# A change to a kernel

A Trainium2 kernel in raw Bass. Each change is traced through the code before it is run; then its result is given, and at the end why.

## The inputs

From the reference program:

~~~python
kernel_name = 'mk_adaln_d1_jaxref_r4_ba4b26'
_drawn_inputs = setup_inputs
def setup_inputs(seed: int=0):
    np.random.seed(seed)
    _w = jnp.asarray
    def _L0_attn_setup():
        import jax, jax.numpy as jnp
        import numpy as np
        NUM_HEADS = 16
        key = jax.random.key(seed)
        k1, k2, k3, k4 = jax.random.split(key, 4)
        B, N, D = (4, 512, 256)
        inputs = jax.random.normal(k1, (B, N, D), dtype=jnp.float32)
        w_in = jax.random.normal(k2, (3 * D, D), dtype=jnp.float32) * D ** (-0.5)
        w_out = jax.random.normal(k3, (D, D), dtype=jnp.float32) * D ** (-0.5)
        b_out = jax.random.normal(k4, (D,), dtype=jnp.float32) * 0.02
        return {'inputs': inputs, 'w_in': w_in, 'w_out': w_out, 'b_out': b_out}
    _L0_attn_in = _L0_attn_setup()
    def _L0_ffn_setup():
        import jax, jax.numpy as jnp
        import numpy as np
        DIM = 256
        def _reference_tuple_inner(x, W_r, W_k, W_v, mu_r, mu_k):
            B, T, C = x.shape
            x_prev = jnp.concatenate([jnp.zeros((B, 1, C), x.dtype), x[:, :-1, :]], axis=1)
            xr = mu_r * x + (1.0 - mu_r) * x_prev
            xk = mu_k * x + (1.0 - mu_k) * x_prev
            r = jax.nn.sigmoid(jnp.einsum('btc,dc->btd', xr, W_r))
            k = jnp.einsum('btc,dc->btd', xk, W_k)
            k_act = jnp.square(jax.nn.relu(k))
            out = r * jnp.einsum('btc,dc->btd', k_act, W_v)
            new_state = x[:, -1, :]
            return (out, new_state)
        key = jax.random.key(seed)
        ks = jax.random.split(key, 6)
        B, T, C = (8, 512, DIM)
        x = jax.random.normal(ks[0], (B, T, C), dtype=jnp.float32)
        s = 1.0 / np.sqrt(C)
        W_r = jax.random.uniform(ks[1], (C, C), jnp.float32, -s, s)
        W_k = jax.random.uniform(ks[2], (C, C), jnp.float32, -s, s)
        W_v = jax.random.uniform(ks[3], (C, C), jnp.float32, -s, s)
        mu_r = jax.random.uniform(ks[4], (C,), jnp.float32)
        mu_k = jax.random.uniform(ks[5], (C,), jnp.float32)
        return {'x': x, 'W_r': W_r, 'W_k': W_k, 'W_v': W_v, 'mu_r': mu_r, 'mu_k': mu_k}
    _L0_ffn_in = _L0_ffn_setup()
    _L0_c = _w((lambda *s: np.random.randn(*s).astype(np.float32) * 0.05)(8, 256))
    _L0_wmod = _w((lambda *s: np.random.randn(*s).astype(np.float32) * 0.05)(256, 6 * 256) * 256 ** (-0.5))
    _d = {'L0_attn_inputs': _L0_attn_in['inputs'], 'L0_attn_w_in': _L0_attn_in['w_in'], 'L0_attn_w_out': _L0_attn_in['w_out'], 'L0_attn_b_out': _L0_attn_in['b_out'], 'L0_ffn_W_r': _L0_ffn_in['W_r'], 'L0_ffn_W_k': _L0_ffn_in['W_k'], 'L0_ffn_W_v': _L0_ffn_in['W_v'], 'L0_ffn_mu_r': _L0_ffn_in['mu_r'], 'L0_ffn_mu_k': _L0_ffn_in['mu_k'], 'L0_c': _L0_c, 'L0_wmod': _L0_wmod}
    _x0 = _d['L0_attn_inputs']
    _d['L0_attn_inputs'] = jax.random.normal(jax.random.fold_in(jax.random.key(seed), 1), (8, 1024, 256), dtype=_x0.dtype)
    del _x0
    return _d
def setup_inputs(seed=0):
    import zlib
    import numpy as np
    out = dict(_drawn_inputs(seed))
    spreads = {}
    factors = {'L0_attn_b_out': 25.454,
     'L0_ffn_W_r': 8.0,
     'L0_ffn_W_k': 3.02,
     'L0_ffn_W_v': 2.769,
     'L0_ffn_mu_r': 8.0,
     'L0_ffn_mu_k': 5.006}
    for name, (base, spread) in spreads.items():
        noise = np.random.default_rng([zlib.crc32(name.encode()), seed]).standard_normal(out[name].shape)
        drawn = base * np.exp(spread * noise) if base else spread * noise
        out[name] = jnp.asarray(drawn.astype(out[name].dtype))
    for name, factor in factors.items():
        out[name] = (out[name] * factor).astype(out[name].dtype)
    return out
~~~

## The kernel

This version passes the check below. Parts that the changes do not touch are left out, as marked.

~~~python
from contextlib import ExitStack
import concourse.bass as bass
from concourse import mybir
F32 = mybir.dt.float32
F32R = mybir.dt.float32r
BF16 = mybir.dt.bfloat16
I32 = mybir.dt.int32
ALU = mybir.AluOpType
ACT = mybir.ActivationFunctionType
AX_X = mybir.AxisListType.X
P = 128
B, N, D, H = 8, 1024, 256, 16
HD = D // H
KC = D // P
NT = N // P
G = 4
HALF = 512
QT = 256
STEPS = 12
# ... lines 20 to 27 left out
COL_STEPS = [(P * j, HALF, j) for j in range(4)] + [(max(HALF, P * j), N, j) for j in range(NT)]
DIAGONAL = [t for t, (q0, _, j) in enumerate(COL_STEPS) if q0 == P * j]
COL_HEADS = [{1: 4, 2: 2, 3: 1, 4: 1}[(q1 - q0) // P] for q0, q1, _ in COL_STEPS]
COL_FIRST = [sum(G // n for n in COL_HEADS[:t]) for t in range(STEPS + 1)]
COLS = COL_FIRST[STEPS]
MT0_AFTER = 3
def row_units():
    units = []
    for i in range(NT):
        spans = [(0, P * (i + 1))] if i < 4 else [(0, HALF), (HALF, P * (i + 1))]
        for second, (k0, k1) in enumerate(spans):
            width = k1 - k0
            heads = min(G, HALF // width)
            heads = 1 if heads == 3 else heads
            units += [(i, range(h, h + heads), k0, k1, second) for h in range(0, G, heads)]
    return units
ROW_UNITS = row_units()
FIRST_HALF = sum(1 for u in ROW_UNITS if u[0] < 4)
MT0 = FIRST_HALF + MT0_AFTER
ORDER = ROW_UNITS[:MT0] + ["mt0"] + ROW_UNITS[MT0:]
MT1 = len(ORDER)
# ... lines 49 to 57 stand in the diff
W_ALL = 3584
def build(nc, x, w_in_t, w_out_t, b_out, w_r_t, w_k_t, w_v_t, mu_r, mu_k, c_t, wmod, out):
    x_tiles = x.rearrange("b (t p) c -> b p t c", p=P)
    out_tiles = out.rearrange("b (t p) c -> b p t c", p=P)
    def wait(eng, sem, value):
        if not (isinstance(value, int) and value <= 0):
            eng.wait_ge(sem, value)
    with ExitStack() as ctx:
# ... lines 66 to 72 left out
        def wait_apart(eng, name, semaphore, value):
            if not (isinstance(value, int) and value <= 0):
                eng.wait_ge(semaphore, value)
                eng.sem_inc(passed[name], 1)
# ... lines 77 to 79 left out
        dense_ps = ps("dense_ps", [P, 2, QT])
        dense_flat = dense_ps[:].rearrange("p a n -> p (a n)")
        w_hi = sb("w_hi", [P, W_ALL], F32R)
        w_lo = sb("w_lo", [P, W_ALL], F32R)
# ... lines 84 to 92 left out
        gates_att = sb("gates_att", [P, 2, D])
# ... lines 94 to 110 left out
        att_n = sb("att_n", [P, KC, N])
        o_hi = sb("o_hi", [P, KC, QT], F32R)
        o_lo = sb("o_lo", [P, KC, QT], F32R)
        xa = sb("xa", [P, NT, D])
        stats_a = sb("stats_a", [P, 2, 6])
        mv_a = sb("mv_a", [P, 2, 2])
        var_a = sb("var_a", [P, 2])
        rstd_a = sb("rstd_a", [P, 2])
        xn_a = sb("xn_a", [P, 2, D])
        h_full = sb("h_full", [P, KC, QT])
        h_hi = sb("h_hi", [P, KC, N], F32R)
        h_lo = sb("h_lo", [P, KC, N], F32R)
        xq = [sb(f"xq{i}", [P, 2, D]) for i in range(2)]
        gated = sb("gated", [P, 2, D])
        mix_out = sb("mix_out", [P, 2, D])
        stats_c = sb("stats_c", [P, 2, 6])
        mv_c = sb("mv_c", [P, 2, 2])
        var_c = sb("var_c", [P, 2])
        rstd_c = sb("rstd_c", [P, 2])
        xn_c = sb("xn_c", [P, 2, D])
        h2 = [sb(f"h2_{i}", [P, KC, 1 + QT]) for i in range(2)]
        h2_diff = sb("h2_diff", [P, KC, QT])
        mixed = sb("mixed", [P, 2, KC, QT])
        mix_hi = sb("mix_hi", [P, 2, KC, QT], F32R)
        mix_lo = sb("mix_lo", [P, 2, KC, QT], F32R)
        recept = sb("recept", [P, 2, D])
        k_relu = sb("k_relu", [P, KC, QT])
        k_sq = sb("k_sq", [P, KC, QT])
        k_hi = sb("k_hi", [P, KC, QT], F32R)
        k_lo = sb("k_lo", [P, KC, QT], F32R)
        xq_tail = [weights[:, 0, i, :].rearrange("p (a d) -> p a d", a=2) for i in range(4)]
        gate_rows = nc.dram_tensor("gate_rows", (B, 3 * D), F32, kind="Internal").ap()
        recip_rows = [nc.dram_tensor(f"recip_rows{i}", (H, HALF), F32, kind="Internal").ap() for i in range(2)]
# ... lines 144 to 171 left out
        att_done = sem("att_done")
        xa_in = sem("xa_in")
        mod_a_done = sem("mod_a_done")
        stats_a_done = sem("stats_a_done")
        mv_a_done = sem("mv_a_done")
        var_a_done = sem("var_a_done")
        rstd_a_done = sem("rstd_a_done")
        xn_a_done = sem("xn_a_done")
        kinds = ("transposed", "qk", "v") + BACK_UNITS
        ready = {k: sem(f"ready_{k}") for k in kinds}
        free = {k: sem(f"free_{k}") for k in kinds}
# ... lines 183 to 193 left out
        o_hi_done = sem("o_hi_done")
        o_lo_done = sem("o_lo_done")
        x1_done = sem("x1_done")
        stats_c_done = sem("stats_c_done")
        mv_c_done = sem("mv_c_done")
        var_c_done = sem("var_c_done")
        rstd_c_done = sem("rstd_c_done")
        xn_c_done = sem("xn_c_done")
        prev_col_done = sem("prev_col_done")
        diff_done = sem("diff_done")
        mixed_done = sem("mixed_done")
        mix_hi_done = sem("mix_hi_done")
# ... lines 206 to 210 left out
        out_done = sem("out_done")
# ... lines 212 to 228 left out
        def has_rows(kind, s):
            return fronts(kind) if s == G - 1 else attends(kind)
# ... lines 231 to 240 left out
        def timeline(b, kind):
            if kind == "drain":
                for t in range((G - 1) * TAIL_LAG + BACK_END):
                    at = [(b - 1, G - 1, t + STEPS)] + [(b, s, t - TAIL_LAG * s) for s in range(G)]
                    yield 0, t, [(bb, s, u) for bb, s, u in at if 0 <= u < BACK_END]
                return
            for s in range(G):
                for t in range(STEPS):
                    at = []
# ... lines 250 to 267 left out
        def quarters(b, s):
            return b * G + (s - G)
# ... lines 270 to 284 left out
        def back_unit(bb, s, u):
            for name, step in BACK_STEPS.items():
                if u == step:
                    return name, quarters(bb, s) + 1
            return None
        def dense_units(b, kind):
            units = []
            for s, t, at in timeline(b, kind):
                f = front_unit(b, kind, s, t)
                if f:
                    units.append((s, t, f[0], f[2]))
                for item in at:
                    u = back_unit(*item)
                    if u:
# ... lines 299 to 310 stand in the diff
        @block.sync
        def _(sp):
            for ap, at, n in ((w_in_t[:, 0:512], W_QK, 512), (w_in_t[:, 512:768], W_V, 256), (w_out_t, W_O, 256),
                              (w_r_t, W_R, 256), (w_k_t, W_K, 256), (w_v_t, W_F, 256)):
                sp.dma_start(w_raw[:, at:at + KC * n].rearrange("p (k n) -> p k n", k=KC),
                             ap.rearrange("(k p) n -> p k n", p=P)).then_inc(w_loaded, 16)
            sp.dma_start(wmod_sb, wmod.rearrange("(k p) n -> p k n", p=P)).then_inc(small_loaded, 16)
            sp.dma_start(c_sb.rearrange("p (k b) -> p k b", k=KC),
# ... lines 319 to 324 left out
            sp.dma_start(xa[:], x_tiles[0:1]).then_inc(xa_in, 16)
# ... lines 326 to 329 left out
            def hold(semaphore, value):
                wait_apart(sp, "sp", semaphore, value)
            def fill_stacks(b, s, half, sides):
# ... lines 333 to 336 left out
                cols = slice(HALF * half, HALF * (half + 1))
                for side in sides:
                    stack, parts, which = ((q_stack, q_parts, Q_PARTS), (k_stack, k_parts, K_PARTS))[side]
                    for r, part in enumerate(which):
                        sp.dma_start(stack[buf][HD * r:HD * (r + 1), :, cols],
                                     parts[part][lo:lo + 64, cols]).then_inc(stack_filled[buf][half], 16)
            def place_values(b, s, half):
                hold(val_copied, b * (2 * G) + (2 * s + half + 1))
                cols = slice(HALF * half, HALF * (half + 1))
# ... lines 346 to 349 left out
            def spread_recips(b, half):
# ... lines 351 to 355 left out
                for c in range(KC):
                    rows = recip_rows[half][8 * c:8 * c + 1, :]
# ... lines 358 to 425 left out
        def _(pool):
# ... lines 427 to 450 left out
            def front(b, kind, s, t):
                unit = front_unit(b, kind, s, t - 1)
                if unit and unit[0] == "qk":
                    _, k, count = unit
                    side = (q_parts, k_parts)[k % 2]
                    cols = slice(HALF * (k % 4 // 2), HALF * (k % 4 // 2 + 1))
                    wait_apart(pool, "pool", free["qk"], count)
                    nc.gpsimd.tensor_copy(side[1][:, cols], qk_rest[:]).then_inc(part2_done, 1)
                    pool.wait_ge(part2_done, count)
                    nc.gpsimd.tensor_tensor(side[2][:, cols], qk_rest[:], side[1][:, cols],
                                            ALU.subtract).then_inc(parts_done, 1)
                if unit and unit[0] == "transposed":
                    _, k, count = unit
                    cols = slice(QT * k, QT * (k + 1))
                    pool.wait_ge(free["transposed"], count)
                    nc.gpsimd.tensor_tensor(h_lo[:, :, cols], h_full[:], h_hi[:, :, cols].bitcast(F32),
                                            ALU.subtract).then_inc(h_lo_done, 1)
                if s == 1 and fronts(kind) and t + 2 in T_STEPS:
                    k = T_STEPS.index(t + 2)
                    rstd(var_a, mv_a, rstd_a, mv_a_done, var_a_done, rstd_a_done, b * 4 + (4 + k + 1))
            def back(b, s, u):
                q = quarters(b, s)
                tail = isinstance(b, int) and b == B
                xr = residual(b, s)
                if u == 1:
# ... lines 476 to 480 left out
                        pool.wait_ge(gates_att_in, b * 16)
                    gb = gates_att[:, 1:2, :].broadcast_to([P, 2, D])
                    nc.gpsimd.tensor_tensor(xr, xr, gb, ALU.add).then_inc(xb_done, 1)
                    pool.wait_ge(o_hi_done, q + 1)
                    nc.gpsimd.tensor_tensor(o_lo[:], att_n[:, :, QT * s:QT * (s + 1)], o_hi[:].bitcast(F32),
# ... lines 486 to 494 stand in the diff
                        nc.gpsimd.tensor_copy(now[:, :, 0:1], before[:, :, QT:QT + 1]).then_inc(prev_col_done, 1)
                    pool.wait_ge(prev_col_done, q + 1)
# ... lines 497 to 509 stand in the diff
                if u == 14:
                    if s == 0:
                        pool.wait_ge(gates_mix_in, b * 16)
                    pool.wait_ge(free["value"], q + 1)
                    gh = gates_mix[:].rearrange("p (a n) -> p a n", a=1).broadcast_to([P, 2, D])
                    nc.gpsimd.tensor_tensor(mix_out[:], mix_out[:], gh, ALU.mult).then_inc(scaled_done, 1)
                    pool.wait_ge(scaled_done, q + 1)
                    nc.gpsimd.tensor_tensor(xr, xr, mix_out[:], ALU.add).then_inc(out_done, 1)
                    pool.wait_ge(out_done, q + 1)
                    nc.gpsimd.dma_start(out_tiles[bass.ds(b - 1, 1), :, 2 * s:2 * s + 2, :], xr
# ... lines 520 to 529 left out
        def _(act):
            act.wait_ge(w_loaded, 96)
            nc.scalar.activation(w_hi[:], w_raw, ACT.Copy).then_inc(w_hi_done, 1)
# ... lines 533 to 535 left out
            def exps(b, s, t, c):
                q0, q1, _ = COL_STEPS[t]
# ... lines 538 to 540 left out
                if h == 0:
                    wait(act, val_done, val_index(b, s, t) - 1)
                bank, _ = bank_of(COLS * s + c, COLS * G)
# ... lines 544 to 546 left out
            def copy_values(b, s, half):
                act.wait_ge(val_done, val_index(b, s, 12 if half else 4))
                wait(act, att_placed[half], (b * G + s) * 32)
                nc.scalar.activation(val_out[half][:], val_ps[:], ACT.Copy).then_inc(val_copied, 1)
            def front(b, kind, s, t):
                unit = front_unit(b, kind, s, t)
                if not unit:
                    return
                name, k, count = unit
                act.wait_ge(ready[name], count)
                if name == "v":
                    if k == 0:
                        wait(act, val_done, val_index(b, 0, 0))
                    nc.scalar.activation(v_ones[:, 2 * k:2 * k + 2, :, :, 0],
                                         dense_ps[:].rearrange("p a (h d) -> p a h d", h=H), ACT.Copy
                                         ).then_inc(free["v"], 1)
                if name == "qk":
                    if k % 4 == 0:
                        for i in range(2):
                            for half in range(2):
                                wait(act, stack_filled[i][half], (b * 2 + (1 if s == 0 else 2)) * FILL)
                    side, half = (q_parts, k_parts)[k % 2], k % 4 // 2
                    nc.scalar.activation(side[0][:, HALF * half:HALF * (half + 1)], dense_flat, ACT.Copy
                                         ).then_inc(part1_done, 1)
                if name == "transposed":
                    if k == 0:
                        act.wait_ge(mod_a_done, b + 2)
                    wait(act, h_lo_done, count - 1)
                    for c in range(KC):
                        nc.scalar.activation(h_full[:, c, :], dense_ps[:, c, :], ACT.Identity,
                                             bias=mod_front[:, c:c + 1], scale=mod_front[:, 2 + c:3 + c])
                    for c in range(KC):
                        last = nc.scalar.activation(h_hi[:, c, QT * k:QT * (k + 1)], dense_ps[:, c, :],
# ... lines 580 to 592 stand in the diff
                    for c in range(KC):
# ... lines 594 to 611 stand in the diff
                    nc.scalar.activation(k_hi[:], k_relu[:], ACT.Square).then_inc(k_hi_done, 1)
# ... lines 613 to 618 stand in the diff
                        back(*item)
                    for c in units[len(units) // 2:]:
                        exps(b, s, t, c)
                    if t == 0 and has_late(kind, s):
                        copy_values(*((b - 1, G - 1) if s == 0 else (b, s - 1)), 1)
                    if t == 4 and attends(kind):
                        copy_values(b, s, 0)
                    front(b, kind, s, t)
            pipeline(nc.scalar, body)
        @block.vector
        def _(dve):
# ... lines 630 to 632 left out
            nc.vector.tensor_tensor(w_lo[:], w_raw, w_hi[:].bitcast(F32), ALU.subtract).then_inc(setup_done, 1)
            dve.wait_ge(tanh_done, 1)
            nc.vector.scalar_tensor_tensor(c_silu, c_tanh, 1.0, c_sb, ALU.add, ALU.mult).then_inc(setup_chain, 1)
            dve.wait_ge(setup_chain, 1)
            nc.vector.tensor_scalar(c_silu, c_silu, 0.5, None, ALU.mult).then_inc(silu_done, 1)
# ... lines 638 to 648 left out
            nc.vector.tensor_scalar(gate_abs, gate_val, -1.0, None, ALU.mult).then_inc(setup_chain, 1)
            nc.vector.tensor_scalar(gate_sgn, gate_val, 0.0, 2.0, ALU.is_ge, ALU.mult).then_inc(setup_chain, 1)
# ... lines 651 to 665 left out
            def maximum(b, s, u):
                at = unit_index(b, s, u)
                bank = row_ps[bank_of(UNITS * ((s + 1) % G) + u, UNITS * G)[0]]
                dve.wait_ge(rows_ready, at + 1)
                if u == MT1 or ORDER[u] == "mt0":
                    half = int(u == MT1)
                    wait(dve, max_placed[half], (b * G + (s + 1)) * 48)
                    nc.vector.tensor_copy(max_rows[half][:], bank[:].bitcast(BF16)[0:3 * G, 0:HALF]
                                          ).then_inc(max_done, 1)
                    return
                i, heads, k0, k1, second = ORDER[u]
                dest = (max_b[:, i - 4] if second else max_a[:, i])[:, heads[0]:heads[-1] + 1]
                nc.vector.reduce_max(dest, bank[:, 0:len(heads) * (k1 - k0)].rearrange(
                    "p (h k) -> p h k", h=len(heads)), AX_X).then_inc(max_done, 1)
                if u == FIRST_HALF - 1:
                    split_max(b, s, 0, at + 1)
                if u == MT1 - 1:
                    split_max(b, s, 1, at + 1)
            def split_max(b, s, half, upto):
                chain = b * (7 * G) + (7 * (s + 1) + 3 * half)
                dve.wait_ge(max_done, upto)
                src = max_a[:, 4 * half:4 * half + 4]
                parts = max_parts[half]
                if half:
                    nc.vector.tensor_tensor(src, src, max_b[:], ALU.max).then_inc(max_chain, 1)
                    chain = chain + 1
                    dve.wait_ge(max_chain, chain)
                nc.vector.tensor_scalar(parts[:, :, 0:G], src, -1.0, None, ALU.mult).then_inc(max_chain, 1)
                dve.wait_ge(max_chain, chain + 1)
                nc.vector.scalar_tensor_tensor(max_rest[:], src, -1.0, parts[:, :, 0:G], ALU.mult,
                                               ALU.subtract).then_inc(max_chain, 1)
                dve.wait_ge(max_chain, chain + 2)
                nc.vector.tensor_copy(parts[:, :, G:2 * G], max_rest[:]).then_inc(max_chain, 1)
                dve.wait_ge(max_chain, chain + 3)
# ... lines 700 to 718 stand in the diff
                if t == 0:
                    nc.vector.tensor_copy(mod_front[:], mod_t[:, bass.ds(b * 8 + 8, 4)]).then_inc(mod_a_done, 1)
# ... lines 721 to 734 stand in the diff
                    _, k, count = unit
                    side, half = (q_parts, k_parts)[k % 2], k % 4 // 2
                    dve.wait_ge(part1_done, count)
                    wait(dve, parts_done, count - 1)
                    nc.vector.tensor_tensor(qk_rest[:], dense_flat,
                                            side[0][:, HALF * half:HALF * (half + 1)],
                                            ALU.subtract).then_inc(free["qk"], 1)
# ... lines 742 to 747 stand in the diff
                if u == 0 and s < 2:
                    dve.wait_ge(recip_in[s], b * 32)
                    wait(dve, o_lo_done, quarters(b, 0) - (2 if s == 0 else 0))
# ... lines 751 to 800 stand in the diff
                        reciprocals(b - 1, 1)
            pipeline(nc.vector, body)
        @block.tensor
        def _(pe):
            pe.wait_ge(silu_done, 1)
            silu = c_silu.rearrange("p (k b) -> p k b", k=KC)
            for i, col in enumerate((0, P, D, D + P, 3 * D, 3 * D + P, 4 * D, 4 * D + P)):
                for c in range(KC):
                    nc.tensor.matmul(col_ps[0][:, B * i:B * (i + 1)], wmod_sb[:, c, col:col + P], silu[:, c, :],
                                     start=(c == 0), stop=(c == KC - 1))
# ... lines 811 to 817 left out
            def score_columns(b, s, t, c):
                q0, q1, j = COL_STEPS[t]
                n = COL_HEADS[t]
                if c in (0, COL_FIRST[4]):
                    pe.wait_ge(max_placed[t // 4], b * (48 * G) + 48 * (s + 1))
                bank, ago = bank_of(COLS * s + c, COLS * G)
                wait(pe, exp_done, exp_index(b, s, c) + (1 - ago))
                for i in range(n):
                    h = (c - COL_FIRST[t]) * n + i
                    last = nc.tensor.matmul(col_ps[bank][:, i * (q1 - q0):(i + 1) * (q1 - q0)],
                                            k_stack[s % 2][:, h, P * j:P * (j + 1)],
                                            q_stack[s % 2][:, h, q0:q1], start=(i == 0), stop=(i == n - 1),
                                            skip_group_check=True)
                last.then_inc(cols_ready, 1)
            def row_unit(b, s, u):
                at = unit_index(b, s, u)
                number, ago = bank_of(UNITS * ((s + 1) % G) + u, UNITS * G)
                bank = row_ps[number]
                if u in (0, FIRST_HALF):
                    pe.wait_ge(stack_filled[(s + 1) % 2][int(u > 0)], (b * 2 + ((s + 1) // 2 + 1)) * FILL)
                wait(pe, max_done, at + (1 - ago))
                if u == MT1 or ORDER[u] == "mt0":
                    half = int(u == MT1)
                    pe.wait_ge(max_split, b * (2 * G) + (2 * (s + 1) + half + 1))
                    for i in range(4):
                        last = nc.tensor.transpose(bank[:].bitcast(BF16)[0:3 * G, P * i:P * (i + 1)],
                                                   max_parts[half][:, i, :], ident_bf[:])
                    last.then_inc(rows_ready, 1)
                    return
                i, heads, k0, k1, _ = ORDER[u]
                width = k1 - k0
                stack = (s + 1) % 2
                diagonal = k1 == P * (i + 1)
                for n, h in enumerate(heads):
                    end = n == len(heads) - 1
                    last = nc.tensor.matmul(bank[:, n * width:(n + 1) * width],
                                            q_stack[stack][0:ROWS, h, P * i:P * (i + 1)],
                                            k_stack[stack][0:ROWS, h, k0:k1],
                                            start=(n == 0), stop=(end and not diagonal), skip_group_check=True)
                    if diagonal:
                        last = nc.tensor.matmul(bank[:, (n + 1) * width - P:(n + 1) * width], ident_bf[:],
                                                causal[:], start=False, stop=end, skip_group_check=True)
                last.then_inc(rows_ready, 1)
            def values(b, s, t):
# ... lines 862 to 865 left out
                else:
                    pe.wait_ge(exp_done, exp_index(b, s, COL_FIRST[t + 1]))
                if t in (0, 4):
                    wait(pe, val_copied, b * (2 * G) + (2 * s + t // 4))
                if s == 0 and t in (0, 2, 8):
                    pe.wait_ge(free["v"], b * 4 + {0: 1, 2: 2, 8: 4}[t])
                for h in range(G):
                    last = nc.tensor.matmul(val_ps[32 * h:32 * h + 32, q0 - base:q1 - base],
                                            v_ones[:, j, G * s + h].rearrange("p d a -> p (d a)"),
                                            weights[:, t % 2, h, 0:q1 - q0],
# ... lines 876 to 986 stand in the diff
    import concourse.bacc as bacc
    from concourse.bass_utils import run_bass_kernel_spmd
    w_in = np.asarray(inputs["L0_attn_w_in"])
    by_head = w_in[:2 * D].reshape(2, H // G, G, HD, D).transpose(0, 1, 3, 2, 4).reshape(2 * D, D)
    arrays = {
        "x": np.ascontiguousarray(inputs["L0_attn_inputs"]),
        "w_in_t": np.ascontiguousarray(np.concatenate([by_head, w_in[2 * D:]]).T),
# ... lines 994 to 1009 left out
~~~

## The check

Each version is built for the chip and then run in the instruction-level simulator with its race detector on. The run must end, and the outputs must be finite and agree with the reference within bounds. A version can fail by a data race, a semaphore race, a deadlock, NaN or inf, wrong values, a read of memory that it has not written, or a refusal by the build. The simulator fills memory that was never written with NaN and refuses most reads of bytes that still belong to an earlier tile.

## Change 1, to the kernel above

~~~diff
--- before.py
+++ after.py
@@ -49,9 +49,9 @@
 UNITS = MT1 + 1
 PER_STEP = [2, 3, 3, 3, 3, 4, 4, 5, 5, 4, 2, 1]
 assert sum(PER_STEP) == len(ORDER)
-V_STEPS, QK_STEPS, T_STEPS = (0, 1, 2, 3), (4, 6, 7, 8), (4, 6, 8, 10)
+V_STEPS, QK_STEPS, T_STEPS = (0, 1, 2, 3), (4, 5, 7, 8), (3, 5, 7, 9)
 BACK_UNITS = ("out", "norm", "recept", "key", "value")
-BACK_STEPS = dict(zip(BACK_UNITS, (2, 5, 9, 10, 13)))
+BACK_STEPS = dict(zip(BACK_UNITS, (2, 6, 10, 11, 13)))
 BACK_END = 15
 TAIL_LAG = 5
 W_QK, W_V, W_O, W_R, W_K, W_F = 0, 1024, 1536, 2048, 2560, 3072
@@ -299,12 +299,6 @@
                         units.append((s, t, *u))
             return units
         BEFORE = {"start": "first", "second": "start", "mid": "second", "last": "mid", "drain": "last"}
-        def gaps(t):
-            first, n = sum(PER_STEP[:t]), PER_STEP[t]
-            out = [[] for _ in range(5)]
-            for k in range(n):
-                out[k * 5 // n].append(first + k)
-            return out
         def residual(bb, s):
             return xq_tail[s] if isinstance(bb, int) and bb == B else xq[s % 2][:]
         block = ctx.enter_context(nc.Block())
@@ -486,9 +480,9 @@
                                             ALU.subtract).then_inc(o_lo_done, 1)
                 if u == 4:
                     rstd(var_c, mv_c, rstd_c, mv_c_done, var_c_done, rstd_c_done, q + 1)
-                if u == 6:
+                if u == 7:
                     now, before = h2[s % 2], h2[1 - s % 2]
-                    wait_apart(pool, "pool", mixed_done, q * 2)
+                    wait_apart(pool, "pool", mixed_done, q * 4)
                     if s == 0:
                         nc.gpsimd.memset(now[:, :, 0:1], 0.0).then_inc(prev_col_done, 1)
                     else:
@@ -497,13 +491,13 @@
                     pool.wait_ge(free["norm"], q + 1)
                     nc.gpsimd.tensor_tensor(h2_diff[:], now[:, :, 1:1 + QT], now[:, :, 0:QT],
                                             ALU.subtract).then_inc(diff_done, 1)
-                if u == 8:
+                if u == 9:
                     wait(pool, ready["key"], q)
                     for m in range(2):
                         pool.wait_ge(mix_hi_done, q * 2 + (m + 1))
                         nc.gpsimd.tensor_tensor(mix_lo[:, m], mixed[:, m], mix_hi[:, m].bitcast(F32),
                                                 ALU.subtract).then_inc(mix_lo_done, 1)
-                if u == 11:
+                if u == 12:
                     pool.wait_ge(k_hi_done, q + 1)
                     nc.gpsimd.tensor_tensor(k_lo[:], k_sq[:], k_hi[:].bitcast(F32), ALU.subtract
                                             ).then_inc(k_lo_done, 1)
@@ -580,13 +574,9 @@
                                                     ACT.Identity, bias=mod_front[:, c:c + 1],
                                                     scale=mod_front[:, 2 + c:3 + c])
                     last.then_inc(free["transposed"], 1)
-            def back(b, s, u):
+            def back_evacuate(b, s, u):
                 q = quarters(b, s)
-                if u == 1:
-                    act.wait_ge(att_done, b * 2 - (1 if s < 2 else 0))
-                    wait(act, ready["out"], q)
-                    nc.scalar.activation(o_hi[:], att_n[:, :, QT * s:QT * (s + 1)], ACT.Copy).then_inc(o_hi_done, 1)
-                if u == 6:
+                if u == 7:
                     act.wait_ge(ready["norm"], q + 1)
                     if s == 0:
                         act.wait_ge(mod_c_done, b)
@@ -594,18 +584,25 @@
                         last = nc.scalar.activation(h2[s % 2][:, c, 1:1 + QT], dense_ps[:, c, :], ACT.Identity,
                                                     bias=mod_back[:, c:c + 1], scale=mod_back[:, 2 + c:3 + c])
                     last.then_inc(free["norm"], 1)
-                if u == 8:
-                    wait(act, ready["key"], q)
-                    for m in range(2):
-                        act.wait_ge(mixed_done, q * 2 + (m + 1))
-                        nc.scalar.activation(mix_hi[:, m], mixed[:, m], ACT.Copy).then_inc(mix_hi_done, 1)
-                if u == 10:
+                if u == 11:
                     act.wait_ge(ready["recept"], q + 1)
                     wait(act, free["value"], q)
                     nc.scalar.activation(recept[:], dense_ps[:], ACT.Tanh, scale=0.5).then_inc(free["recept"], 1)
-                if u == 11:
+                if u == 12:
                     act.wait_ge(ready["key"], q + 1)
                     nc.scalar.activation(k_relu[:], dense_ps[:], ACT.Relu).then_inc(free["key"], 1)
+            def back(b, s, u):
+                q = quarters(b, s)
+                if u == 1:
+                    act.wait_ge(att_done, b * 2 - (1 if s < 2 else 0))
+                    wait(act, ready["out"], q)
+                    nc.scalar.activation(o_hi[:], att_n[:, :, QT * s:QT * (s + 1)], ACT.Copy).then_inc(o_hi_done, 1)
+                if u == 9:
+                    wait(act, ready["key"], q)
+                    for m in range(2):
+                        act.wait_ge(mixed_done, q * 4 + (2 * m + 2))
+                        nc.scalar.activation(mix_hi[:, m], mixed[:, m], ACT.Copy).then_inc(mix_hi_done, 1)
+                if u == 12:
                     act.wait_ge(free["key"], q + 1)
                     wait(act, ready["value"], q)
                     nc.scalar.activation(k_sq[:], k_relu[:], ACT.Square)
@@ -613,6 +610,8 @@
             def body(b, kind):
                 for s, t, at in timeline(b, kind):
                     units = range(COL_FIRST[t], COL_FIRST[t + 1]) if attends(kind) else ()
+                    for item in at:
+                        back_evacuate(*item)
                     for c in units[:len(units) // 2]:
                         exps(b, s, t, c)
                     for item in at:
@@ -700,19 +699,21 @@
                 nc.vector.tensor_tensor(parts[:, :, 2 * G:3 * G], max_rest[:], parts[:, :, G:2 * G],
                                         ALU.subtract).then_inc(max_split, 1)
             def layernorm_stats(src, stats, mv, stats_done, mv_done, count):
-                for i in range(2):
-                    last = nc.vector.bn_stats(stats[:, i, :], src[:, i, :])
-                last.then_inc(stats_done, 1)
-                wait_apart(dve, "dve", stats_done, count)
+                nc.vector.bn_stats(stats[:, 0, :], src[:, 0, :]).then_inc(stats_done, 1)
+                nc.vector.bn_stats(stats[:, 1, :], src[:, 1, :]).then_inc(stats_done, 1)
+                yield
+                wait_apart(dve, "dve", stats_done, 2 * count)
                 for i in range(2):
                     last = nc.vector.bn_aggr(mv[:, i, :], stats[:, i, :])
                 last.then_inc(mv_done, 1)
+                yield
             def layernorm_apply(src, mv, rstd, dst, rstd_done, done, count):
                 dve.wait_ge(rstd_done, count)
                 for i in range(2):
                     last = nc.vector.tensor_scalar(dst[:, i, :], src[:, i, :], mv[:, i, 0:1], rstd[:, i:i + 1],
                                                    ALU.subtract, ALU.mult)
                 last.then_inc(done, 1)
+                yield
             def front(b, kind, s, t):
                 if not (s == 1 and fronts(kind)):
                     return
@@ -721,14 +722,14 @@
                 if t + 1 in T_STEPS:
                     k = T_STEPS.index(t + 1)
                     wait(dve, ready["transposed"], b * 4 + (4 + k))
-                    layernorm_apply(xa[:, 2 * k:2 * k + 2, :], mv_a, rstd_a, xn_a, rstd_a_done, xn_a_done,
-                                    b * 4 + (4 + k + 1))
+                    yield from layernorm_apply(xa[:, 2 * k:2 * k + 2, :], mv_a, rstd_a, xn_a, rstd_a_done,
+                                               xn_a_done, b * 4 + (4 + k + 1))
                 if t + 2 in T_STEPS:
                     k = T_STEPS.index(t + 2)
                     if k == 0:
                         dve.wait_ge(xa_in, b * 16 + 32)
-                    layernorm_stats(xa[:, 2 * k:2 * k + 2, :], stats_a, mv_a, stats_a_done, mv_a_done,
-                                    b * 4 + (4 + k + 1))
+                    yield from layernorm_stats(xa[:, 2 * k:2 * k + 2, :], stats_a, mv_a, stats_a_done, mv_a_done,
+                                               b * 4 + (4 + k + 1))
             def rest_of_qk(b, kind, s, t):
                 unit = front_unit(b, kind, s, t)
                 if unit and unit[0] == "qk":
@@ -742,6 +743,17 @@
             def reciprocals(b, half):
                 dve.wait_ge(att_placed[half], b * (32 * G) + 32 * G)
                 nc.vector.reciprocal(sums[half][:], sums[half][:]).then_inc(recip_done, 1)
+            def back_evacuate(b, s, u):
+                q = quarters(b, s)
+                if u == 3:
+                    dve.wait_ge(ready["out"], q + 1)
+                    ga = gates_att[:, 0:1, :].broadcast_to([P, 2, D])
+                    nc.vector.tensor_tensor(gated[:], dense_ps[:], ga, ALU.mult).then_inc(free["out"], 1)
+                if u == 14:
+                    dve.wait_ge(ready["value"], q + 1)
+                    wait(dve, out_done, q)
+                    nc.vector.scalar_tensor_tensor(mix_out[:], recept[:], 1.0, dense_ps[:], ALU.add, ALU.mult
+                                                   ).then_inc(free["value"], 1)
             def back(b, s, u):
                 q = quarters(b, s)
                 xr = residual(b, s)
@@ -751,50 +763,52 @@
                     cols = slice(HALF * s, HALF * (s + 1))
                     nc.vector.tensor_tensor(att_n[:, :, cols], att[:, :, cols], recips[:], ALU.mult
                                             ).then_inc(att_done, 1)
+                    yield
                 if u == 0 and s == 0:
                     nc.vector.tensor_copy(mod_back[:], mod_t[:, bass.ds(b * 8 - 4, 4)]).then_inc(mod_c_done, 1)
                 if u == 3:
-                    dve.wait_ge(ready["out"], q + 1)
-                    ga = gates_att[:, 0:1, :].broadcast_to([P, 2, D])
-                    nc.vector.tensor_tensor(gated[:], dense_ps[:], ga, ALU.mult).then_inc(free["out"], 1)
                     dve.wait_ge(free["out"], q + 1)
                     dve.wait_ge(xb_done, q + 1)
                     nc.vector.tensor_tensor(xr, xr, gated[:], ALU.add).then_inc(x1_done, 1)
+                    yield
                 if u == 4:
                     dve.wait_ge(x1_done, q + 1)
-                    layernorm_stats(xr, stats_c, mv_c, stats_c_done, mv_c_done, q + 1)
+                    yield from layernorm_stats(xr, stats_c, mv_c, stats_c_done, mv_c_done, q + 1)
                 if u == 5:
                     wait(dve, ready["norm"], q)
-                    layernorm_apply(xr, mv_c, rstd_c, xn_c, rstd_c_done, xn_c_done, q + 1)
-                if u == 7:
+                    yield from layernorm_apply(xr, mv_c, rstd_c, xn_c, rstd_c_done, xn_c_done, q + 1)
+                if u == 8:
                     dve.wait_ge(diff_done, q + 1)
                     wait(dve, mix_lo_done, q * 2)
                     for m in range(2):
                         for c in range(KC):
-                            last = nc.vector.scalar_tensor_tensor(
+                            nc.vector.scalar_tensor_tensor(
                                 mixed[:, m, c, :], h2_diff[:, c, :], mus[:, m, c:c + 1],
-                                h2[s % 2][:, c, 0:QT], ALU.mult, ALU.add)
-                        last.then_inc(mixed_done, 1)
-                if u == 14:
-                    dve.wait_ge(ready["value"], q + 1)
-                    wait(dve, out_done, q)
-                    nc.vector.scalar_tensor_tensor(mix_out[:], recept[:], 1.0, dense_ps[:], ALU.add, ALU.mult
-                                                   ).then_inc(free["value"], 1)
+                                h2[s % 2][:, c, 0:QT], ALU.mult, ALU.add).then_inc(mixed_done, 1)
+                            yield
+            def pieces_of(b, kind, s, t, at):
+                for item in at:
+                    yield from back(*item)
+                yield from front(b, kind, s, t)
             def body(b, kind):
                 for s, t, at in timeline(b, kind):
-                    units = gaps(t) if has_rows(kind, s) else [[]] * 5
+                    units = range(sum(PER_STEP[:t]), sum(PER_STEP[:t + 1])) if has_rows(kind, s) else ()
+                    pieces = pieces_of(b, kind, s, t, at)
+                    for item in at:
+                        back_evacuate(*item)
                     if t == 0 and attends(kind):
                         maximum(b, s - 1, MT1)
-                    for u in units[0]:
+                    for n, u in enumerate(units):
                         maximum(b, s, u)
-                    for item in at:
-                        back(*item)
-                    front(b, kind, s, t)
-                    for u in units[1] + units[2] + units[3]:
-                        maximum(b, s, u)
-                    rest_of_qk(b, kind, s, t)
-                    for u in units[4]:
-                        maximum(b, s, u)
+                        next(pieces, None)
+                        if n == len(units) - 2:
+                            for _ in pieces:
+                                pass
+                            rest_of_qk(b, kind, s, t)
+                    for _ in pieces:
+                        pass
+                    if len(units) < 2:
+                        rest_of_qk(b, kind, s, t)
                     if t == 8 and s == G - 1 and attends(kind):
                         reciprocals(b, 0)
                     if t == 4 and s == 0 and backs(kind):
@@ -876,111 +890,116 @@
                                             start=(j == 0), stop=(q0 == P * j and q1 == q0 + P),
                                             skip_group_check=True)
                 last.then_inc(val_done, 1)
-            def product(dst, a_hi, a_lo, b_hi, b_lo):
+            def product(dst, a_hi, a_lo, b_hi, b_lo, done=None, wide=False):
                 for c in range(KC):
                     nc.tensor.matmul(dst, a_hi(c), b_hi(c), start=(c == 0), stop=False)
+                    if wide and c == 1:
+                        yield
                     nc.tensor.matmul(dst, a_hi(c), b_lo(c), start=False, stop=False)
+                    if wide and c == 0:
+                        yield
                     last = nc.tensor.matmul(dst, a_lo(c), b_hi(c), start=False, stop=(c == KC - 1))
-                return last
+                    if done and c == KC - 1:
+                        last.then_inc(done, 1)
+                    if not wide:
+                        yield
             def w(part, at, n, lo=0, hi=None):
                 return lambda c: part[:, at + c * n + lo:at + c * n + (n if hi is None else hi)]
-            def qk_unit(chunk, k):
-                side, half = k % 2, k // 2
-                at = D * side + P * chunk
-                cols = slice(HALF * half, HALF * (half + 1))
-                return product(dense_flat, w(w_hi, W_QK, 512, at, at + P), w(w_lo, W_QK, 512, at, at + P),
-                               lambda c: h_hi[:, c, cols], lambda c: h_lo[:, c, cols])
             def transposes(src):
                 for i in range(2):
                     for c in range(KC):
                         last = nc.tensor.transpose(dense_ps[:, c, P * i:P * (i + 1)], src[:, i, P * c:P * (c + 1)],
                                                    ident[:])
                 return last
-            def tokens_times(a_hi, a_lo, at):
+            def tokens_times(a_hi, a_lo, at, done, first=0):
                 for i in range(2):
-                    cols = slice(P * i, P * (i + 1))
-                    last = product(dense_ps[:, i, :], lambda c: a_hi[:, c, cols], lambda c: a_lo[:, c, cols],
-                                   w(w_hi, at, D), w(w_lo, at, D))
-                return last
+                    cols = slice(first + P * i, first + P * (i + 1))
+                    yield from product(dense_ps[:, i, :], lambda c: a_hi[:, c, cols], lambda c: a_lo[:, c, cols],
+                                       w(w_hi, at, D), w(w_lo, at, D), done if i else None)
             def front(unit):
                 name, k, count = unit
                 if name == "v":
-                    for i in range(2):
-                        cols = slice(P * (2 * k + i), P * (2 * k + i + 1))
-                        last = product(dense_ps[:, i, :], lambda c: h_hi[:, c, cols], lambda c: h_lo[:, c, cols],
-                                       w(w_hi, W_V, D), w(w_lo, W_V, D))
+                    yield from tokens_times(h_hi, h_lo, W_V, ready["v"], QT * k)
                 if name == "qk":
                     if k == 0:
                         pe.wait_ge(h_lo_done, (count - 1) // 2 + 4)
-                    last = qk_unit(k // 4, k % 4)
+                    side, half = k % 4 % 2, k % 4 // 2
+                    at = D * side + P * (k // 4)
+                    cols = slice(HALF * half, HALF * (half + 1))
+                    yield from product(dense_flat, w(w_hi, W_QK, 512, at, at + P), w(w_lo, W_QK, 512, at, at + P),
+                                       lambda c: h_hi[:, c, cols], lambda c: h_lo[:, c, cols], ready["qk"], True)
+                    yield
                 if name == "transposed":
                     pe.wait_ge(xn_a_done, count)
-                    last = transposes(xn_a)
-                last.then_inc(ready[name], 1)
+                    transposes(xn_a).then_inc(ready["transposed"], 1)
+                    yield
             def back(b, s, u):
-                unit = back_unit(b, s, u)
-                if not unit:
-                    return
-                name, count = unit
+                name, count = back_unit(b, s, u)
                 if name == "out":
                     pe.wait_ge(o_lo_done, count)
-                    last = tokens_times(o_hi[:], o_lo[:], W_O)
+                    yield from tokens_times(o_hi, o_lo, W_O, ready["out"])
                 if name == "norm":
                     pe.wait_ge(xn_c_done, count)
-                    last = transposes(xn_c)
+                    transposes(xn_c).then_inc(ready["norm"], 1)
+                    yield
                 if name == "recept":
                     pe.wait_ge(mix_lo_done, count * 2 - 1)
-                    last = tokens_times(mix_hi[:, 0], mix_lo[:, 0], W_R)
+                    yield from tokens_times(mix_hi[:, 0], mix_lo[:, 0], W_R, ready["recept"])
                 if name == "key":
                     pe.wait_ge(mix_lo_done, count * 2)
                     for m in range(KC):
-                        last = product(dense_ps[:, m, :], w(w_hi, W_K, D, P * m, P * (m + 1)),
-                                       w(w_lo, W_K, D, P * m, P * (m + 1)),
-                                       lambda c: mix_hi[:, 1, c, :], lambda c: mix_lo[:, 1, c, :])
+                        yield from product(dense_ps[:, m, :], w(w_hi, W_K, D, P * m, P * (m + 1)),
+                                           w(w_lo, W_K, D, P * m, P * (m + 1)),
+                                           lambda c: mix_hi[:, 1, c, :], lambda c: mix_lo[:, 1, c, :],
+                                           ready["key"] if m else None)
                 if name == "value":
                     pe.wait_ge(k_lo_done, count)
-                    last = tokens_times(k_hi[:], k_lo[:], W_F)
-                last.then_inc(ready[name], 1)
+                    yield from tokens_times(k_hi, k_lo, W_F, ready["value"])
+            PIECES = {"v": 4, "qk": 3, "transposed": 1, "out": 4, "norm": 1, "recept": 4, "key": 4, "value": 4}
             def body(b, kind):
-                dense = dense_units(b, kind)
+                claims = dense_units(b, kind)
                 before = [None] if kind == "first" else [dense_units(b - 1, BEFORE[kind])[-1]]
                 def claim_dense():
                     if before[0]:
                         pe.wait_ge(free[before[0][2]], before[0][3])
-                    before[0] = dense.pop(0)
+                    before[0] = claims.pop(0)
+                def dense_pieces(unit, backs_now):
+                    if unit:
+                        claim_dense()
+                        yield from front(unit)
+                    for item in backs_now:
+                        claim_dense()
+                        yield from back(*item)
                 for s, t, at in timeline(b, kind):
                     cols = attends(kind)
                     late = (b, s, t - 1) if t else (b - 1, G - 1, STEPS - 1) if s == 0 else (b, s - 1, STEPS - 1)
                     has_values = cols if t else has_late(kind, s)
                     unit = front_unit(b, kind, s, t)
                     backs_now = [item for item in at if back_unit(*item)]
-                    work = (4 * cols + 4 * has_values + 6 * bool(unit) + 6 * len(backs_now)) or 1
-                    rows = iter(range(sum(PER_STEP[:t]), sum(PER_STEP[:t + 1])) if has_rows(kind, s) else ())
-                    total, state = (PER_STEP[t] if has_rows(kind, s) else 0), [0, 0]
-                    def rows_after(amount):
-                        state[0] += amount
-                        while state[1] < min(total, (total * state[0] + work // 2) // work):
-                            row_unit(b, s, next(rows))
-                            state[1] += 1
-                    for c in range(COL_FIRST[t], COL_FIRST[t + 1]) if cols else ():
-                        score_columns(b, s, t, c)
+                    dense = dense_pieces(unit, backs_now)
+                    n_dense = (PIECES[unit[0]] if unit else 0) + sum(PIECES[back_unit(*i)[0]] for i in backs_now)
+                    rows = list(range(sum(PER_STEP[:t]), sum(PER_STEP[:t + 1]))) if has_rows(kind, s) else []
+                    units = list(range(COL_FIRST[t], COL_FIRST[t + 1])) if cols else []
+                    n_rows, n_units = len(rows), len(units)
+                    for k in range(n_units):
+                        score_columns(b, s, t, units[k])
                         if t:
-                            rows_after(COL_HEADS[t])
+                            for u in rows[n_rows * k // n_units:n_rows * (k + 1) // n_units]:
+                                row_unit(b, s, u)
+                        for _ in range(n_dense * k // n_units, n_dense * (k + 1) // n_units):
+                            next(dense)
                     if t == 0 and cols:
                         row_unit(b, s - 1, MT1)
-                        rows_after(4)
+                    if t == 0 or not n_units:
+                        for u in rows[:n_rows - n_rows // 2]:
+                            row_unit(b, s, u)
                     if has_values:
                         values(*late)
-                        rows_after(4)
-                    if unit:
-                        claim_dense()
-                        front(unit)
-                        rows_after(6)
-                    for item in backs_now:
-                        claim_dense()
-                        back(*item)
-                        rows_after(6)
-                    rows_after(work)
+                    if t == 0 or not n_units:
+                        for u in rows[n_rows - n_rows // 2:]:
+                            row_unit(b, s, u)
+                    for _ in dense:
+                        pass
             pipeline(nc.tensor, body)
 def kernel(**inputs):
     import numpy as np
~~~

### Trace

1. Hunks in order.
- Constants: `QK_STEPS` becomes (4,5,7,8), `T_STEPS` (3,5,7,9), `BACK_STEPS` out 2, norm 6, recept 10, key 11, value 13. `V_STEPS` stays (0,1,2,3).
- `gaps` is removed (DVE row spacing).
- Pool `back`: diff work at u 7, mix_lo at 9, k_lo at 12; the `mixed_done` wait is now `q * 4`.
- ACT: `back_evacuate` (norm u 7, recept 11, key 12) is issued at step start; `back` keeps o_hi, mix_hi and k_sq/k_hi.
- DVE: stats, apply, front and back become generators; `stats_done` gets two increments per call, `mixed_done` four per quarter; `back_evacuate` handles out and value; pieces run between maxima.
- PE: `product` and its callers become generators; dense matmuls into `dense_ps` run between `score_columns` calls; `PIECES` counts them.

2. Counts first. `stats[:,0]` and `stats[:,1]` each increment, and the wait is `2 * count`: first call 2, second 4. Mixed: quarter q adds m0c0, m0c1, m1c0, m1c1; ACT waits `q * 4 + (2 * m + 2)`, which is 2 and 4 for q=0, and Pool waits `q * 4`. All increments come from one strict FIFO engine, so these thresholds name the right writes.

3. Does `PIECES` match the yields? `tokens_times`: two products of KC=2 yields give 4. `qk` wide: one yield in c=0, one in c=1, one trailing, 3. Transposes: 1. Key: 2 × 2 = 4. So `next(dense)` never runs off the end. The lambdas read `cols` late, but `cols` changes only after the inner generator finishes.

4. Does each evacuation still follow its unit by a step? Out 2→DVE 3, norm 6→ACT 7, recept 10→ACT 11, key 11→ACT 12, value 13→DVE 14. Producers: xn_c at 5, mix_lo at 9, k_lo at 12. The chain is in step order.

5. Buffers of moved work. `h2[s % 2]` is rewritten by ACT at u 7 after `ready["norm"]`, which follows xn_c at u 5 on DVE, itself after quarter q-1's mixed pass; its readers are finished. `mixed` is guarded by `wait(dve, mix_lo_done, q * 2)`, `mix_hi` by `wait(act, ready["key"], q)`, `recept` by `free["value"]`, `mix_out` by `out_done`. Nothing is left open there.

6. Drain, where quarters lag by 5: key (u 11) of s and norm (u 6) of s+1 share a step. PE claims norm by waiting on `free["key"]`; ACT at the next step evacuates the items in order, key of s (u 12) before norm of s+1 (u 7). No columns exist in the drain, so this resolves.

7. A step holding two dense units while columns are also running: does the second claim wait on something that itself needs later columns? In the drain the carried item is `(b - 1, G - 1, t + STEPS)`, kept while u < 15. The steady lines of `timeline` are left out, but `BACK_END` = 15 against `STEPS` = 12 means units 12, 13 and 14 of a quarter must fall in steps 0, 1 and 2 of the next one. Value (u 13) therefore lands at t=1. The v unit k=1 also lands at t=1 of s=0: `V_STEPS[1]` is 1, ACT's k=0 case waits on all values of the previous batch, and `values` waits on `free["v"]` only when s == 0.

8. Run PE at s=0, t=1 of such a batch. `COL_STEPS[1]` = (128, 512, 1), three blocks wide, so `COL_HEADS[1]` = 1 and there are G/1 = 4 columns, c = 4..7. `n_dense` = 4 (v) + 4 (value) = 8, `n_units` = 4.
- k=0: column 4, then pieces 0 and 1.
- k=1: column 5, then pieces 2 and 3; the v product is finished and increments `ready["v"]`.
- k=2: column 6, then `range(4, 6)`. Piece 4 resumes the generator: `front` ends, the loop over `backs_now` calls `claim_dense`, which issues `pe.wait_ge(free["v"], count)` for this very k=1 unit.
- k=3: column 7 is issued only after that wait.

9. Who increments `free["v"]`? Only ACT's `front`: the Copy to `v_ones` with `.then_inc(free["v"], 1)`. ACT's body at t=1: `back_evacuate`, `exps` for c 4 and 5, `back`, `exps` for c 6 and 7, and `front(b, kind, s, t)` last. The opening lines of `exps` are left out, yet it consumes the bank for which `score_columns` does `last.then_inc(cols_ready, 1)`, so the exponential of column 7 must wait for column 7's increment.

10. Is there an escape? ACT cannot reach `front` before the exponentials of column 7, as its instructions are in order. PE cannot issue column 7 past its own wait: the LDWEIGHTS pull-ahead described in the Trainium skill's tensor engine page leaves matmuls in program order. `free["v"]` holds count-1, and no other engine increments it. The cycle is PE wait on `free["v"]` → ACT front → exps(7) → PE column 7 → the same PE wait. The removed code issued every column of the step before `claim_dense`, so this cycle is new.

11. Neighbouring steps, for contrast. t=2, s=0: two columns, 8 pieces (v k=2, then out); the v pieces follow column 0 and the claim for out follows column 1, the last. That one resolves, as ACT reaches `front` with all columns available. Step t=0 carries only v, and its claim needs only an earlier unit. `QK_STEPS` and `T_STEPS` no longer meet any of 2, 6, 10 and 11. The fault is at t=1 alone.

12. DVE: could the new `back_evacuate` at step start lock up sooner? u=14 waits for value, issued by PE in the previous step, whose rows need only maxima already issued. It adds no cycle by itself.

13. Weighing: counts and buffers hold. The t=1 cycle does not depend on schedule, since it comes from program order on two in-order queues, and it appears at the first batch that has both a v unit and a carried value unit. The forecast is a deadlock there, before outputs can be compared. The remaining uncertainty is the unprinted steady part of `timeline` and the head of `exps`.

Verdict before the run: it deadlocks (chance of passing: 5 in 100).

### Result

The version deadlocked.

~~~text
DeadlockException: Deadlock detected!
simulate(): machine quiescent with 7 timeline(s) still parked — deadlock:
  Core 0: ACT waits for PE, PE waits for ACT.
  The program has branches, so an instruction said to be still to come may never run.
  Core 0: ACT is stuck at I-3566 (Activation, kernel.py:538): cols_ready (Sem126) is 311 and must be >= 312. PE I-10872 (Matmult, kernel.py:841) adds 1 on each pass of its loop, and PE is stuck in that loop at I-10992; 303 more instructions would add to it.
  Core 0: PE is stuck at I-10992 (EventSemaphore, just before kernel.py:895): free_v (Sem156) is 9 and must be >= 10. ACT I-3540 (Activation, kernel.py:554) adds 1 on each pass of its loop, and ACT is stuck in that loop at I-3566; 7 more instructions would add to it.
  Core 0: PL is stuck at I-1729 (EventSemaphore, just before kernel.py:443): exp_done (Sem127) is 311 and must be >= 312. ACT I-3504 (Activation, kernel.py:538) adds 1 on each pass of its loop, and ACT is stuck in that loop at I-3566; 303 more instructions would add to it.
  Core 0: DVE is stuck at I-6347 (TensorReduce, kernel.py:677): rows_ready (Sem120) is 364 and must be >= 365. PE I-10913 (Matmult, kernel.py:857) adds 1 on each pass of its loop, and PE is stuck in that loop at I-10992; 280 more instructions would add to it.
  Core 0: SP is stuck at I-672 (EventSemaphore, just before kernel.py:369): out_done (Sem194) is 3 and must be >= 4. PL I-1756 (TensorTensor, kernel.py:511) would add 1, but comes 11 instructions after I-1729, where PL is stuck; 12 more instructions would add to it.
~~~

## Trying a fix

Step 10 of the trace found this cycle: PE I-10992 before line 895 is the claim wait, with `free_v` 9 of 10, and ACT I-3566 needs `cols_ready` 312 while it is 311. The second claim must follow the step's last `score_columns`.

~~~diff
--- before.py
+++ after.py
@@ -978,5 +978,6 @@
                     backs_now = [item for item in at if back_unit(*item)]
                     dense = dense_pieces(unit, backs_now)
-                    n_dense = (PIECES[unit[0]] if unit else 0) + sum(PIECES[back_unit(*i)[0]] for i in backs_now)
+                    names = ([unit[0]] if unit else []) + [back_unit(*i)[0] for i in backs_now]
+                    n_dense = PIECES[names[0]] if names else 0
                     rows = list(range(sum(PER_STEP[:t]), sum(PER_STEP[:t + 1]))) if has_rows(kind, s) else []
                     units = list(range(COL_FIRST[t], COL_FIRST[t + 1])) if cols else []
~~~

Only the first unit's pieces now run between columns; its last piece increments `ready` before yielding. The closing `for _ in dense` makes the second claim after every column, row and late value, so ACT can reach `front` and free `dense_ps`. At t=1 four v pieces spread over four columns, and value follows. No threshold changes. The risk is a second fault later in the batch or in the drain, where left-out waits meet the shifted steps. Chance of passing: 80 in 100.

The patched version passed the check.

The pass confirms that the shifted steps and counts hold once the second claim follows the columns; the patched version was not run on a chip. It cures the fault. It gives up some of the threading at s=0, where a v unit comes first in the step: at t=1 the value pieces are no longer threaded between columns, and at t=2 those of out come after the late `values` instead of before them. A unit that is alone in its step is still threaded. The printed code shows no other place to mend.

## Why change 1 failed

The rule comes from the code and the message: a wait must not precede, on its own engine, work that the incrementing engine needs first. Before the change every column of a step was issued ahead of `claim_dense`, which protected these lines. A chip would hang too: ACT's queue is strict FIFO, matmuls keep program order, and the Trainium skill's page on debugging hangs lists unsatisfiable semaphore waits as a cause (not run).

The trace in hindsight. The forecast of a deadlock was right. Steps 8 to 10 decided it, and they hold. Step 7 rested on the left-out steady lines of `timeline`, and step 9 on the left-out head of `exps`; the message settles both. The counts also place the stop: `COLS` is 38, or 152 per batch, so 2 × 152 + 8 = 312 is column 7 of the third attending batch. The trace gave only "the first batch that has both a v unit and a carried value unit", which agrees, since the carried quarter is the fourth and `out_done` stood at 3.

To carry over. When work is threaded between the instructions that feed another engine, find each wait inside the threaded pieces. Check that the engine which satisfies it does not first need an instruction still to be issued behind that wait, above all in steps where two units share one buffer.
